# A change to a kernel

A Trainium2 kernel in raw Bass. Each change is traced through the code before it is run; then its result is given, and at the end why.

## The inputs

From the reference program:

~~~python
kernel_name = 'mk_xattn_ffn_d2_seqx_r4_f62e88'
~~~

The reference program's inputs, by name, type and shape:

~~~text
x: float32 [4, 1024, 256]
ctx_768: float32 [4, 64, 192]
mask_BxS2_bk0: bool [4, 64]
L0_xattn_W_q: float32 [256, 512]
L0_xattn_W_k: float32 [192, 512]
L0_xattn_W_v: float32 [192, 512]
L0_xattn_W_o: float32 [512, 256]
L0_xattn_b_o: float32 [256]
L0_ffn_Wr: float32 [256, 8]
L0_ffn_W1: float32 [8, 256, 1024]
L0_ffn_W2: float32 [8, 1024, 256]
L1_xattn_w_q: float32 [256, 1024]
L1_xattn_w_k: float32 [192, 1024]
L1_xattn_w_v: float32 [192, 1024]
L1_xattn_w_o: float32 [1024, 256]
L1_xattn_b_o: float32 [256]
L1_ffn_Wg: float32 [256, 8]
L1_ffn_W11: float32 [8, 256, 512]
L1_ffn_W12: float32 [8, 256, 512]
L1_ffn_W2: float32 [8, 512, 256]
~~~

## The kernel

This version passes the check below. Parts that the changes do not touch are left out, as marked.

~~~python
from contextlib import ExitStack
import numpy as np
import concourse.bass as bass
import concourse.mybir as mybir
from concourse.alu_op_type import AluOpType as ALU
F32 = mybir.dt.float32
F32R = mybir.dt.float32r
BF16 = mybir.dt.bfloat16
I32 = mybir.dt.int32
U8 = mybir.dt.uint8
ACT = mybir.ActivationFunctionType
AX = mybir.AxisListType
P = 128
B, SEQ, D = 4, 1024, 256
TOK = B * SEQ
NT = TOK // P
KC = D // P
KEYS, CTX, DH = 64, 192, 64
CP = CTX // 2
E = 8
EPS = 1e-5
BIG = -3.3895313892515355e38
G = 4
CAP = int(1.25 * TOK / E)
F0 = 1024
D0_ROWS = E * CAP + TOK
F1 = 512
T1 = 256
ROOM = TOK + T1
IDLE_ROW = E * ROOM
D1_ROWS = IDLE_ROW + T1
NT1 = (2 * TOK + E * (T1 - 1)) // T1
META = 4
DW = D + META
def is_int(v):
    return isinstance(v, (int, np.integer))
def wait(eng, sem, value):
    if not is_int(value) or value > 0:
        eng.wait_ge(sem, value)
class Chain:
    def __init__(self, eng, sem, round_, n):
        self.eng, self.sem, self.base, self.n, self.j = eng, sem, round_ * n, n, 0
    def __call__(self, ins):
# ... lines 44 to 49 stand in the diff
    def __init__(self, nc):
        self.nc = nc
        self.keep = ExitStack()
        self.sems = []
        self.phases = 0
    def sb(self, stack, name, shape, dt=F32):
        return stack.enter_context(self.nc.sbuf_tensor(name, shape, dt))
    def sem(self, name):
        s = self.nc.alloc_semaphore(name=name)
        self.sems.append(s)
        return s
    def phase(self):
        self.nc.clear_and_free_semaphores(self.sems)
        self.sems = []
        self.nc.all_engine_barrier()
        self.phases += 1
        self.s_land = self.sem(f"landing{self.phases}")
def constants(p, ins):
    nc, k = p.nc, p.keep
    p.x = p.sb(k, "x", [P, NT, D])
    p.ident = p.sb(k, "ident", [P, P])
    p.ones_r = p.sb(k, "ones_r", [1, P], F32R)
    p.ones_b = p.sb(k, "ones_b", [P, P], BF16)
    p.below = p.sb(k, "below", [P, P], BF16)
    p.half = p.sb(k, "half", [P, 1])
    p.eps = p.sb(k, "eps", [P, 2])
    p.first8 = p.sb(k, "first8", [P, 1, E])
    p.expert8 = p.sb(k, "expert8", [P, 1, E])
    p.token = p.sb(k, "token", [P, NT])
# ... lines 79 to 81 left out
    p.factor0 = p.sb(k, "factor0", [P, NT])
    p.row0 = p.sb(k, "row0", [P, NT], I32)
    p.cum = p.sb(k, "cum", [P, G + 1, E])
    p.psum = k.enter_context(nc.psum_tensor("psum", [P, 8, 512], F32))
    s_x, s_c, s_i, s_z = p.sem("x_loaded"), p.sem("const_memset"), p.sem("const_select"), p.sem("zero_fill")
    s_v = p.sem("const_cast")
    with ExitStack() as st:
        zero = p.sb(st, "zero", [P, 2560])
        bo = p.sb(st, "bo", [1, 2, D])
        with nc.Block() as block:
            @block.sync
            def _(e):
                e.dma_start(p.x[:, :, :], ins["x"].rearrange("(t p) d -> p t d", p=P)).then_inc(s_x, 16)
                e.dma_start(bo[:, 0, :], ins["bo0"]).then_inc(s_x, 16)
                e.dma_start(bo[:, 1, :], ins["bo1"]).then_inc(s_x, 16)
# ... lines 97 to 101 left out
                e.dma_start(p.d1[IDLE_ROW:IDLE_ROW + T1, :].rearrange("(p r) d -> p (r d)", p=P),
                            zero[:, 0:T1 // P * DW]).then_inc(s_z, 16)
                e.dma_start(p.out[TOK:TOK + T1, :].rearrange("(p r) d -> p (r d)", p=P),
                            zero[:, 0:T1 // P * D]).then_inc(s_z, 16)
# ... lines 106 to 108 left out
            def _(e):
                e.memset(zero[:, :], 0.0).then_inc(s_c, 1)
                e.memset(p.ident[:, :], 0.0).then_inc(s_c, 1)
                e.memset(p.ones_b[:, :], 1.0).then_inc(s_c, 1)
                e.memset(p.half[:, :], -0.5).then_inc(s_c, 1)
                e.memset(p.eps[:, 0:1], 0.0).then_inc(s_c, 1)
                e.memset(p.eps[:, 1:2], EPS).then_inc(s_c, 1)
                e.memset(p.cum[:, :, :], 0.0).then_inc(s_c, 1)
# ... lines 117 to 121 left out
                e.iota(p.iota_i[:, :], pattern=[[P, NT]], base=0, channel_multiplier=1).then_inc(s_i, 1)
            @block.vector
            def _(e):
                e.wait_ge(s_i, 3)
                e.tensor_copy(p.token[:, :], p.iota_i[:, :]).then_inc(s_v, 1)
# ... lines 127 to 134 left out
def attention_setup(p, layer, ins, st):
    nc = p.nc
    H = 8 if layer == 0 else 16
    PR, W, INNER = H // 2, H * KEYS, H * DH
    NB = W // 512
# ... lines 140 to 143 left out
    with ExitStack() as tmp:
# ... lines 145 to 161 left out
        ps = p.psum
        RING_M = 2
        with nc.Block() as block:
            @block.sync
            def _(e):
# ... lines 167 to 169 left out
                e.dma_start(wqT[:, :, :], ins[f"wqT{layer}"].rearrange("(r p) d -> p r d", p=P)).then_inc(s_w, 16)
                e.dma_start(wo[:, :, :], ins[f"wo{layer}"].rearrange("(r p) d -> p r d", p=P)).then_inc(s_wo, 16)
                if layer == 0:
                    e.dma_start(keep_u[:, :], ins["mask"].to_broadcast([P, B * KEYS])).then_inc(s_wo, 16)
# ... lines 174 to 178 left out
            def _(e):
                e.wait_ge(s_w, 64)
                for j in range(2 * PR):
                    w, r = (wk, j) if j < PR else (wv, j - PR)
                    wait(e, s_kvc, j - 3)
                    for c in range(2):
                        mm = e.matmul(ps[:, j % 4, 0:B * KEYS], w[:, c, r * P:(r + 1) * P], ctxT[:, c, :],
                                      start=(c == 0), stop=(c == 1))
                    mm.then_inc(s_kv, 1)
                e.wait_ge(s_kvc, 2 * PR)
                with e.Fori(0, B) as b:
                    for c in range(KC):
                        r2 = c % RING_M
                        e.wait_ge(s_mlo, b * KC + c + 1)
                        for r in range(PR):
                            mm = e.matmul(ps[:, r2 * NB + r // 4, (r % 4) * P:(r % 4 + 1) * P],
                                          wqT[:, r, c * P:(c + 1) * P], kd[:, r, b, :], start=True, stop=True)
                        mm.then_inc(s_m, 1)
# ... lines 197 to 203 left out
            def _(e):
                e.sem_inc(s_mlo, RING_M)
                e.sem_inc(s_nlo, 4)
                with e.Fori(0, B) as b:
                    for c in range(KC):
                        if layer == 0:
                            e.wait_ge(s_full, b * KC + c + 1)
                            src, scale = full[:, c, :], 1.0
                        else:
                            e.wait_ge(s_m, b * KC + c + 1)
                            src, scale = ps[:, c * NB:(c + 1) * NB, :].rearrange("p a b -> p (a b)"), 0.125
                        e.sem_inc(p.s_land, 1)
                        e.activation(m_hi[:, b, c, :], src, ACT.Copy, scale=scale).then_inc(s_mhi, 1)
                with e.Fori(0, B) as b:
                    for r in range(PR):
                        e.wait_ge(s_n, b * PR + r + 1)
                        e.sem_inc(p.s_land, 1)
                        e.activation(n_hi[:, b, r, :], ps[:, 4 + r % 4, 0:D], ACT.Copy).then_inc(s_nhi, 1)
            @block.vector
            def _(e):
# ... lines 224 to 232 left out
                if layer == 0:
# ... lines 234 to 236 left out
                    for b in range(B):
                        e.tensor_scalar(masked[:, b, :].rearrange("p (h k) -> p h k", h=H),
                                        keep[0:1, b, :, :].to_broadcast([1, H, KEYS]),
                                        -BIG, BIG, ALU.mult, ALU.add)
                with e.Fori(0, B) as b:
                    for c in range(KC):
                        if layer == 0:
                            e.wait_ge(s_m, b * KC + c + 1)
                            e.scalar_tensor_tensor(full[:, c, :].rearrange("p (h k) -> p h k", h=H),
                                                   ps[:, c, :].rearrange("p (h k) -> p h k", h=H), 0.125,
                                                   keep[:, b, :, :].to_broadcast([P, H, KEYS]),
                                                   ALU.mult, ALU.mult).then_inc(s_full, 1)
                            e.wait_ge(s_mhi, b * KC + c + 1)
                            e.tensor_tensor(m_lo[:, b, c, :], full[:, c, :], m_hi[:, b, c, :].bitcast(F32),
                                            ALU.subtract).then_inc(s_mlo, 1)
                        else:
                            e.wait_ge(s_mhi, b * KC + c + 1)
                            e.scalar_tensor_tensor(m_lo[:, b, c, :],
                                                   ps[:, c * NB:(c + 1) * NB, :].rearrange("p a b -> p (a b)"),
                                                   0.125, m_hi[:, b, c, :].bitcast(F32),
                                                   ALU.mult, ALU.subtract).then_inc(s_mlo, 1)
                with e.Fori(0, B) as b:
                    for r in range(PR):
                        e.wait_ge(s_nhi, b * PR + r + 1)
                        e.tensor_tensor(n_lo[:, b, r, :], ps[:, 4 + r % 4, 0:D], n_hi[:, b, r, :].bitcast(F32),
                                        ALU.subtract).then_inc(s_nlo, 1)
    return m_hi, m_lo, n_hi, n_lo, masked
def attention(p, layer, ins, mats, st):
    nc, ps = p.nc, p.psum
# ... lines 266 to 271 stand in the diff
    wr = p.sb(st, n + "wr", [P, KC, E])
    xn = p.sb(st, n + "xn", [P, 2, D])
    xT_hi = p.sb(st, n + "xT_hi", [P, 2, KC, P], F32R)
    xT_lo = p.sb(st, n + "xT_lo", [P, 2, KC, P], F32R)
    prob = p.sb(st, n + "prob", [P, 2, W])
# ... lines 277 to 300 stand in the diff
    S = lambda name: p.sem(n + name)
    s_wr = S("wr_loaded")
# ... lines 303 to 320 stand in the diff
        return flat(ps[:, T_BANK:T_BANK + NB, :])
    def cap(t, last=NT):
        return min(t, last) if is_int(t) else t
    def run(eng, body):
        for g in (-2, -1, 0, 1):
            body(g)
        with eng.Fori(2, 6) as g:
# ... lines 328 to 335 stand in the diff
            e.dma_start(wr[:, :, :], ins[f"wr{layer}"].rearrange("(c p) e -> p c e", p=P)).then_inc(s_wr, 16)
            if layer == 1:
                out_t = p.out[0:TOK, :].rearrange("(t p) d -> p t d", p=P)
                with e.Fori(0, NT) as t:
                    e.wait_ge(s_res, t + 1)
                    e.dma_start(out_t[:, t, :], p.x[:, t, :]).then_inc(s_store, 16)
                e.wait_ge(s_store, 16 * NT)
        def pe_body(e, g):
            if is_int(g):
                seq = (g // 2, (g + 1) // 2)
            else:
                seq = tuple(e.snap(v >> 1, min_val=0, max_val=B - 1) for v in (g, g + 1))
            for k in range(G):
                t = g * G + k
                if ok(t):
                    wait(e, s_p, t + 1)
                    wait(e, s_pTlo, t)
# ... lines 353 to 379 stand in the diff
                            e.matmul(bank, p.ones_b[0:1, :], masked[:, b, :], start=True, stop=False)
                        for c in range(KC):
                            for j, (a, m) in enumerate(((xT_hi, m_hi), (xT_lo, m_hi), (xT_hi, m_lo))):
                                mm = e.matmul(bank, a[:, k % 2, c, :], m[:, b, c, q * 512:(q + 1) * 512],
# ... lines 384 to 415 stand in the diff
            run(e, lambda g: pe_body(e, g))
        def act_body(e, g):
# ... lines 418 to 447 stand in the diff
        def pool_body(e, g):
            for k in range(G):
# ... lines 450 to 461 stand in the diff
                    q = (k + 1) % 2
# ... lines 463 to 501 stand in the diff
            c(e.tensor_tensor(a1[:, :, :], a1[:, :, :], p.first8[:, :, :].to_broadcast(bc), ALU.mult))
            c(e.tensor_reduce(r2[:, :, 0], a1[:, :, :], AX.X, ALU.max))
            c(e.tensor_tensor(oh1[:, :, :], a1[:, :, :], r2[:, :, :].to_broadcast(bc), ALU.is_equal))
            if layer == 1:
                c(e.scalar_tensor_tensor(flat(sh2[:, :, :]), flat(oh1[:, :, :]), BIG, flat(sh[:, :, :]), ALU.mult, ALU.add))
                c(e.tensor_reduce(r1[:, :, 0], sh2[:, :, :], AX.X, ALU.max))
                c(e.tensor_tensor(a2[:, :, :], sh2[:, :, :], r1[:, :, :].to_broadcast(bc), ALU.is_equal))
# ... lines 509 to 658 stand in the diff
def experts_capacity(p, ins):
    nc, ps = p.nc, p.psum
    FC, TC = F0 // P, CAP // P
    HALVES = ((0, 3), (3, 2))
    n = "E0_"
    with ExitStack() as st:
        w1 = p.sb(st, n + "w1", [P, KC, F0])
        w2 = p.sb(st, n + "w2", [P, FC, D])
        w1_hi, w1_lo = (p.sb(st, n + x, [P, 2, KC, F0], F32R) for x in ("w1_hi", "w1_lo"))
        w2_hi, w2_lo = (p.sb(st, n + x, [P, 2, FC, D], F32R) for x in ("w2_hi", "w2_lo"))
        xin = p.sb(st, n + "xin", [P, TC, D])
        xT_hi, xT_lo = (p.sb(st, n + x, [P, KC, CAP], F32R) for x in ("xT_hi", "xT_lo"))
        h_hi, h_lo = (p.sb(st, n + x, [P, 2, FC, 3 * P], F32R) for x in ("h_hi", "h_lo"))
        y = p.sb(st, n + "y", [P, 2, 3, D])
        S = lambda name: p.sem(n + name)
        s_w1, s_w2, s_x = S("w1_loaded"), S("w2_loaded"), S("x_loaded")
        s_w1hi, s_w1lo, s_w2hi, s_w2lo, s_used = S("w1_hi"), S("w1_lo"), S("w2_hi"), S("w2_lo"), S("weights_used")
        s_xT, s_xThi, s_xTlo, s_up = S("xT"), S("xT_hi"), S("xT_lo"), S("up")
        s_hhi, s_hlo, s_dn, s_y, s_st = S("h_hi"), S("h_lo"), S("down"), S("y_copied"), [S("y_stored0"), S("y_stored1")]
        w1_d = ins["w1"].rearrange("e (c p) f -> p e c f", p=P)
        w2_d = ins["w2"].rearrange("e (m p) d -> p e m d", p=P)
        rows = p.d0[0:E * CAP, :].rearrange("(e c p) d -> p e c d", p=P, c=TC)
        UP_BANK, X_BANK, Y_BANK = 0, 4, 6
        def pairs(eng, body):
# ... lines 683 to 689 left out
        def load(q, e):
# ... lines 691 to 694 left out
            wait(q, s_xT, TC * e)
            q.dma_start(xin[:, :, :], rows[:, e, :, :]).then_inc(s_x, 16)
        with nc.Block() as block:
# ... lines 698 to 712 left out
            def transposes(q, e, c0, c1):
                if c0 == 0:
                    q.wait_ge(s_x, 16 * (e + 1))
                for c in range(c0, c1):
                    wait(q, s_xTlo, TC * e + c + (0, -2, -1, -1, -1)[c])
                    for kc in range(KC):
                        mm = q.transpose(ps[:, X_BANK + bank_of(e, c), kc * P:(kc + 1) * P],
                                         xin[:, c, kc * P:(kc + 1) * P], p.ident[:, :])
                    mm.then_inc(s_xT, 1)
# ... lines 722 to 724 left out
            def _(q):
                transposes(q, 0, 0, TC)
                def up(e, par, h):
                    c0, cn = HALVES[h]
                    q.wait_ge(s_xTlo, TC * e + TC)
                    if h == 0:
                        q.wait_ge(s_w1lo, e + 1)
                    for m in range(FC):
# ... lines 733 to 736 left out
                        for c in range(KC):
                            for a, x in ((w1_hi, xT_hi), (w1_hi, xT_lo), (w1_lo, xT_hi)):
                                mm = q.matmul(bank, a[:, par, c, m * P:(m + 1) * P], x[:, c, c0 * P:(c0 + cn) * P],
                                              start=(k == 0), stop=(k == 3 * KC - 1))
                                k += 1
                        mm.then_inc(s_up, 1)
                def down(e, par, h):
# ... lines 744 to 747 left out
                    for c in range(cn):
# ... lines 749 to 752 left out
                        for m in range(FC):
                            for a, w in ((h_hi, w2_hi), (h_lo, w2_hi), (h_hi, w2_lo)):
                                mm = q.matmul(bank, a[:, h, m, c * P:(c + 1) * P], w[:, par, m, :],
# ... lines 756 to 847 left out
def experts_top2(p, ins):
    nc, ps = p.nc, p.psum
    FC, TC = F1 // P, T1 // P
    n = "E1_"
    with ExitStack() as st:
# ... lines 853 to 857 left out
        xT_hi, xT_lo = (p.sb(st, n + x, [P, KC, T1], F32R) for x in ("xT_hi", "xT_lo"))
# ... lines 859 to 880 left out
        S = lambda name: p.sem(n + name)
        s_z, s_tb, s_tab, s_tail = S("zeros"), S("table_steps"), S("table"), S("tails_zeroed")
        s_w, s_x = S("weights_loaded"), [S("x_loaded0"), S("x_loaded1")]
        s_whi, s_wlo, s_xT, s_xThi, s_xTlo = S("w_hi"), S("w_lo"), S("xT"), S("xT_hi"), S("xT_lo")
        s_up, s_sg, s_hf, s_hhi, s_hlo, s_dn, s_y = (S(x) for x in ("up", "silu", "h", "h_hi", "h_lo", "down", "y_scaled"))
        s_mt, s_wt, s_add = S("meta_steps"), S("weights_of_rows"), S("rows_added")
        UP_BANK, X_BANK, Y_BANK = 0, 4, 6
# ... lines 888 to 898 left out
        def land(eng, i):
            if not is_int(i):
                eng.sem_inc(p.s_land, 1)
        with nc.Block() as block:
# ... lines 903 to 930 left out
            def _(q):
                def transposes(i, par):
                    q.wait_ge(s_x[par], 16 * ((i + 2) // 2 if is_int(i) else ((i + 2) >> 1)))
                    wait(q, s_xTlo, i)
                    for c in range(TC):
                        for kc in range(KC):
                            mm = q.transpose(ps[:, X_BANK + kc, c * P:(c + 1) * P],
                                             xin[:, par, c, kc * P:(kc + 1) * P], p.ident[:, :])
                    mm.then_inc(s_xT, 1)
                def body(i, par, last):
                    q.wait_ge(s_xTlo, i + 1)
                    q.wait_ge(s_wlo, 3 * i + 2)
                    for m in range(FC):
                        wait(q, s_hf, i * FC + m - 3)
                        for half, (hi, lo) in enumerate(((wg_hi, wg_lo), (wv_hi, wv_lo))):
                            bank = ps[:, UP_BANK + m, half * T1:(half + 1) * T1]
                            k = 0
                            for c in range(KC):
                                for a, x in ((hi, xT_hi), (hi, xT_lo), (lo, xT_hi)):
                                    mm = q.matmul(bank, a[:, par, c, m * P:(m + 1) * P], x[:, c, :],
# ... lines 951 to 957 left out
                    for c in range(TC):
                        wait(q, s_y, TC * i + c - 1)
                        k = 0
                        for m in range(FC):
                            for a, w in ((h_hi, w2_hi), (h_lo, w2_hi), (h_hi, w2_lo)):
                                mm = q.matmul(ps[:, Y_BANK + c, 0:D], a[:, par, m, c * P:(c + 1) * P], w[:, par, m, :],
# ... lines 964 to 993 left out
            def _(q):
# ... lines 995 to 1021 left out
                for r in range(TC):
# ... lines 1023 to 1025 left out
                    last = q.tensor_scalar(shift[:, r, :], p.token[:, r:r + 1], -1.0, float(T1), ALU.mult, ALU.add)
                c(last)
                for r in range(TC):
                    last = q.tensor_tensor(tail_i[:, :, r, 0], tail[:, :, r, 0],
# ... lines 1030 to 1107 left out
    p.s_land = p.sem("landing")
    constants(p, ins)
    for layer in range(2):
# ... lines 1111 to 1126 left out
def kernel(x, ctx_768, mask_BxS2_bk0, L0_xattn_W_q, L0_xattn_W_k, L0_xattn_W_v, L0_xattn_W_o, L0_xattn_b_o,
# ... lines 1128 to 1144 left out
    ins = {name: nc.dram_tensor("in_" + name, v.shape, mybir.dt.from_np(v.dtype), kind="ExternalInput").ap()
# ... lines 1146 to 1150 left out
~~~

## The check

Each version is built for the chip and then run in the instruction-level simulator with its race detector on. The run must end, and the outputs must be finite and agree with the reference within bounds. A version can fail by a data race, a semaphore race, a deadlock, NaN or inf, wrong values, a read of memory that it has not written, or a refusal by the build. The simulator fills memory that was never written with NaN and refuses most reads of bytes that still belong to an earlier tile.

## Change 1, to the kernel above

~~~diff
--- before.py
+++ after.py
@@ -44,6 +44,9 @@
         self.j += 1
         ins.then_inc(self.sem, 1)
         self.eng.wait_ge(self.sem, self.base + self.j)
+    def go(self, ins):
+        self.j += 1
+        ins.then_inc(self.sem, 1)
     def end(self):
         assert self.j == self.n, (self.j, self.n)
 class Program:
@@ -266,6 +269,8 @@
     m_hi, m_lo, n_hi, n_lo, masked = mats
     H = 8 if layer == 0 else 16
     CH = 1 if layer == 0 else 2
+    RA = 7 if layer == 0 else 13
+    RB = 19 if layer == 0 else 22
     PR, W = H // 2, H * KEYS
     NB = W // 512
     n = f"L{layer}_"
@@ -277,24 +282,25 @@
     pT_hi = p.sb(st, n + "pT_hi", [P, PR, P], F32R)
     pT_lo = p.sb(st, n + "pT_lo", [P, PR, P], F32R)
     xf = p.sb(st, n + "xf", [P, 2, D])
-    tails = p.sb(st, n + "tails", [P, 2 * G, META])
     xfT = p.sb(st, n + "xfT", [P, KC, P])
     stage = p.sb(st, n + "stage", [P, G, DW])
+    tails = p.sb(st, n + "tails", [P, 2 * G, META])
     rowf = p.sb(st, n + "rowf", [P, 2 * G, CH])
     row = p.sb(st, n + "row", [P, G, CH], I32)
-    mx, sm, rc = (p.sb(st, n + x, [P, 2, H, 1]) for x in ("mx", "sm", "rc"))
+    nmx, sm, rc = (p.sb(st, n + x, [P, 2, H, 1]) for x in ("neg_max", "sum", "rcp"))
     stats = p.sb(st, n + "stats", [P, 2, 6])
     mv1 = p.sb(st, n + "mv1", [P, G, 2])
     mv2 = p.sb(st, n + "mv2", [P, G, 2])
     mv = p.sb(st, n + "mv", [P, NT, 2])
     rs1 = p.sb(st, n + "rs1", [P, G])
     rs2 = p.sb(st, n + "rs2", [P, NT])
+    nb2 = p.sb(st, n + "nb2", [P, NT])
     lg = p.sb(st, n + "lg", [P, G, E])
     sh, sh2, ex, a1, oh1, a2, oh2, pos, c1, c2 = (p.sb(st, n + x, [P, G, E]) for x in
                                                   ("sh", "sh2", "ex", "a1", "oh1", "a2", "oh2", "pos", "c1", "c2"))
     oh_b = p.sb(st, n + "oh_b", [P, G, E], BF16)
     ranks = p.sb(st, n + "ranks", [P, 2, G, E])
-    r1, r2, r3, r4, r5, r6 = (p.sb(st, n + f"r{j}", [P, G, 1]) for j in range(1, 7))
+    r1, r2, r3, r4, r5 = (p.sb(st, n + f"r{j}", [P, G, 1]) for j in range(1, 6))
     if layer == 1:
         got = p.sb(st, n + "got", [P, G, D])
         gidx = p.sb(st, n + "gidx", [P, G], I32)
@@ -303,18 +309,18 @@
     s_gidx, s_got = S("gather_index"), [S(f"gathered{j}") for j in range(G)]
     s_cmb, s_st1, s_ch1, s_rs1, s_eps1 = S("combined"), S("stats1"), S("bn1"), S("rstd1"), S("eps1")
     s_xn, s_xT, s_xThi, s_xTlo = S("xn"), S("xT"), S("xT_hi"), S("xT_lo")
-    s_sim, s_mx, s_sub, s_exp, s_sum, s_rcp, s_p = (S(x) for x in ("scores", "max", "minus_max", "exp", "sum", "reciprocal", "prob"))
-    s_eT, s_pThi, s_pTlo, s_out, s_res = (S(x) for x in ("pT", "pT_hi", "pT_lo", "output", "residual"))
-    s_ch2, s_st2, s_rs2, s_eps2, s_xf, s_xfT, s_xfTc, s_lgp, s_lg = (
-        S(x) for x in ("bn2", "stats2", "rstd2", "eps2", "xf", "xfT", "xfT_copied", "logits", "logits_copied"))
-    s_ra, s_rb, s_sh, s_rexp, s_oh, s_pos, s_posr, s_meta = (
-        S(x) for x in ("route_a", "route_b", "shifted", "route_exp", "onehot", "ranks", "ranks_copied", "routed"))
-    s_stx, s_stg, s_scat, s_store = S("staged_row"), S("staged_tail"), [S(f"scattered{j}") for j in range(G)], S("x_stored")
+    s_sim, s_mx, s_exp, s_rcp, s_p = (S(x) for x in ("scores", "max", "exp", "reciprocal", "prob"))
+    s_pT, s_pThi, s_pTlo, s_out, s_res = (S(x) for x in ("pT", "pT_hi", "pT_lo", "output", "residual"))
+    s_ch2, s_st2, s_rs2, s_eps2, s_nb2, s_xf, s_xfT, s_xfTc, s_lgp, s_lg = (
+        S(x) for x in ("bn2", "stats2", "rstd2", "eps2", "neg_mean2", "xf", "xfT", "xfT_copied", "logits", "logits_copied"))
+    s_ra, s_rb, s_rexp, s_pos, s_posr = (S(x) for x in ("route_a", "route_b", "route_exp", "ranks", "ranks_copied"))
+    s_stg, s_scat, s_store = S("staged"), [S(f"scattered{j}") for j in range(G)], S("x_stored")
     S_BANK, T_BANK, O_BANK, X_BANK = 0, 4, 6, 7
+    LOGITS, RANKS = slice(0, E), slice(64, 64 + 2 * G * E)
     ok = lambda t: not is_int(t) or 0 <= t < NT
     okg = lambda g: not is_int(g) or 0 <= g < NT // G
     flat = lambda ap: ap.rearrange("p a b -> p (a b)")
-    FIRST = -2 if layer == 1 else -2
+    col = lambda ap, t: ap[:, t:t + 1] if is_int(t) else ap[:, bass.ds(t, 1)]
     def scores_ps(k):
         return flat(ps[:, S_BANK + (k % 2) * NB:S_BANK + (k % 2 + 1) * NB, :])
     def pT_ps():
@@ -328,8 +334,9 @@
             body(g)
         for g in (6, 7, 8, 9):
             body(g)
-    def land(eng):
-        eng.sem_inc(p.s_land, 1)
+    def land(eng, t=None):
+        if not is_int(t):
+            eng.sem_inc(p.s_land, 1)
     with nc.Block() as block:
         @block.sync
         def _(e):
@@ -353,27 +360,29 @@
                     for r in range(PR):
                         mm = e.transpose(ps[:, T_BANK + r // 4, (r % 4) * P:(r % 4 + 1) * P],
                                          prob[:, k % 2, r * P:(r + 1) * P], p.ident[:, :])
-                    mm.then_inc(s_eT, 1)
-                if k == 2 and okg(g - 1):
-                    wait(e, s_oh, g)
-                    wait(e, s_res, cap(t))
-                    e.matmul(ps[:, O_BANK, 0:G * E], p.below[:, :], flat(oh_b[:, :, :]), start=True, stop=True)
-                    e.matmul(ps[:, O_BANK, G * E:2 * G * E], p.ones_b[:, :], flat(oh_b[:, :, :]),
-                             start=True, stop=True).then_inc(s_pos, 1)
+                    mm.then_inc(s_pT, 1)
+                if ok(t + 3) or ok(t - 2):
+                    wait(e, s_xTlo, cap(t + 3))
+                    wait(e, s_lg, cap(t - 2))
+                    if k == 3:
+                        wait(e, s_posr, cap(g, NT // G))
                 if ok(t + 3):
                     wait(e, s_xn, t + 4)
-                    wait(e, s_xTlo, t + 3)
-                    wait(e, s_lg, t - 1)
                     for c in range(KC):
                         mm = e.transpose(ps[:, X_BANK, c * P:(c + 1) * P], xn[:, (k + 3) % 2, c * P:(c + 1) * P],
                                          p.ident[:, :])
                     mm.then_inc(s_xT, 1)
+                if ok(t - 2):
+                    wait(e, s_xf, t - 1)
+                    for c in range(KC):
+                        mm = e.transpose(ps[:, X_BANK, 256 + c * P:256 + (c + 1) * P],
+                                         xf[:, k % 2, c * P:(c + 1) * P], p.ident[:, :])
+                    mm.then_inc(s_xfT, 1)
                 if ok(t + 2):
                     b = seq[(k + 2) // G]
                     wait(e, s_xTlo, t + 3)
-                    wait(e, s_sub, t + 1)
-                    if layer == 0 and not is_int(t):
-                        land(e)
+                    wait(e, s_exp, t + 1)
+                    land(e, t)
                     for q in range(NB):
                         bank = ps[:, S_BANK + (k % 2) * NB + q, :]
                         if layer == 0:
@@ -384,32 +393,30 @@
                                               start=(layer == 1 and c == 0 and j == 0),
                                               stop=(c == KC - 1 and j == 2))
                     mm.then_inc(s_sim, 1)
-                if ok(t - 1):
-                    wait(e, s_xf, t)
+                if ok(t - 2):
+                    wait(e, s_xfTc, t - 1)
                     wait(e, s_xTlo, cap(t + 4))
                     for c in range(KC):
-                        mm = e.transpose(ps[:, X_BANK, 256 + c * P:256 + (c + 1) * P],
-                                         xf[:, (k + 1) % 2, c * P:(c + 1) * P],
-                                         p.ident[:, :])
-                    mm.then_inc(s_xfT, 1)
+                        mm = e.matmul(ps[:, X_BANK, LOGITS], xfT[:, c, :], wr[:, c, :], start=(c == 0), stop=(c == KC - 1))
+                    mm.then_inc(s_lgp, 1)
+                if k == 2 and okg(g - 1):
+                    wait(e, s_ra, g * RA)
+                    wait(e, s_xTlo, cap(t + 4))
+                    e.matmul(ps[:, X_BANK, 64:64 + G * E], p.below[:, :], flat(oh_b[:, :, :]), start=True, stop=True)
+                    e.matmul(ps[:, X_BANK, 64 + G * E:64 + 2 * G * E], p.ones_b[:, :], flat(oh_b[:, :, :]),
+                             start=True, stop=True).then_inc(s_pos, 1)
                 if ok(t):
                     b = seq[0]
-                    wait(e, s_pTlo, t + 1)
                     wait(e, s_res, t)
-                    if k >= 2:
-                        wait(e, s_posr, cap(g, NT // G))
                     o = ps[:, O_BANK, 0:D]
                     e.matmul(o, p.ones_r[:, :], p.bo_hi[:, layer, :], start=True, stop=False)
                     e.matmul(o, p.ones_r[:, :], p.bo_lo[:, layer, :], start=False, stop=False)
+                    wait(e, s_pTlo, t + 1)
+                    land(e, t)
                     for r in range(PR):
                         for j, (a, m) in enumerate(((pT_hi, n_hi), (pT_lo, n_hi), (pT_hi, n_lo))):
                             mm = e.matmul(o, a[:, r, :], m[:, b, r, :], start=False, stop=(r == PR - 1 and j == 2))
                     mm.then_inc(s_out, 1)
-                if ok(t - 1):
-                    wait(e, s_xfTc, t)
-                    for c in range(KC):
-                        mm = e.matmul(ps[:, X_BANK, 0:E], xfT[:, c, :], wr[:, c, :], start=(c == 0), stop=(c == KC - 1))
-                    mm.then_inc(s_lgp, 1)
         @block.tensor
         def _(e):
             e.wait_ge(s_wr, 16)
@@ -418,30 +425,45 @@
             for k in range(G):
                 t = g * G + k
                 if ok(t):
-                    wait(e, s_eT, t + 1)
+                    wait(e, s_pT, t + 1)
                     e.activation(flat(pT_hi[:, :, :]), pT_ps(), ACT.Copy).then_inc(s_pThi, 1)
                 if ok(t + 3):
                     wait(e, s_xT, t + 4)
+                    wait(e, s_xfT, cap(t - 1))
                     e.activation(flat(xT_hi[:, (k + 3) % 2, :, :]), ps[:, X_BANK, 0:D], ACT.Copy).then_inc(s_xThi, 1)
+                if ok(t - 2):
+                    wait(e, s_xfT, t - 1)
+                    e.activation(flat(xfT[:, :, :]), ps[:, X_BANK, 256:512], ACT.Copy).then_inc(s_xfTc, 1)
+                if k == 2 and okg(g - 1):
+                    wait(e, s_ra, (g - 1) * RA + 2)
+                    e.activation(ex[:, :, :], sh[:, :, :], ACT.Exp).then_inc(s_rexp, 1)
+                if ok(t - 8):
+                    slot = (g % 2) * G + k
+                    wait(e, s_rb, (g - 1) * RB)
+                    wait(e, s_nb2, t - 7)
+                    wait(e, s_scat[k], 16 * CH * (g - 2))
+                    land(e)
+                    e.activation(stage[:, k, 0:D], p.x[:, t - 8, :], ACT.Identity, bias=col(nb2, t - 8),
+                                 scale=col(rs2, t - 8))
+                    if layer == 1:
+                        e.activation(stage[:, k, D:DW], tails[:, slot, :], ACT.Copy)
+                    e.activation(row[:, k, :], rowf[:, slot, :], ACT.Copy).then_inc(s_stg, 1)
+                if k == 2 and okg(g - 1):
+                    wait(e, s_pos, g)
+                if ok(t - 2):
+                    wait(e, s_lgp, t - 1)
+                    e.activation(lg[:, (k - 2) % G, :], ps[:, X_BANK, LOGITS], ACT.Copy).then_inc(s_lg, 1)
+                if k == 2 and okg(g - 1):
+                    e.activation(ranks[:, :, :, :].rearrange("p a b c -> p (a b c)"), ps[:, X_BANK, RANKS], ACT.Copy)\
+                        .then_inc(s_posr, 1)
                 if ok(t + 2):
-                    wait(e, s_sub, t + 3)
-                    e.activation(prob[:, k % 2, :], prob[:, k % 2, :], ACT.Exp).then_inc(s_exp, 1)
-                if ok(t - 1):
-                    wait(e, s_xfT, t)
-                    e.activation(flat(xfT[:, :, :]), ps[:, X_BANK, 256:512], ACT.Copy).then_inc(s_xfTc, 1)
-                if k == 1 and okg(g - 1):
-                    wait(e, s_sh, g)
-                    e.activation(ex[:, :, :], sh[:, :, :], ACT.Exp).then_inc(s_rexp, 1)
-                if ok(t - 7):
-                    r = (k + 1) % G
-                    gg = g - 1 if k == 3 else g - 2
-                    slot = (gg % 2 if is_int(gg) else (g + (1 if k == 3 else 0)) % 2) * G + r
-                    wait(e, s_meta, gg + 1)
-                    wait(e, s_scat[r], 16 * CH * gg)
-                    land(e)
-                    if layer == 1:
-                        e.activation(stage[:, r, D:DW], tails[:, slot, :], ACT.Copy)
-                    e.activation(row[:, r, :], rowf[:, slot, :], ACT.Copy).then_inc(s_stg, 1)
+                    q = k % 2
+                    wait(e, s_mx, t + 3)
+                    wait(e, s_pT, t + 1)
+                    for h in range(H):
+                        last = e.activation(prob[:, q, h * KEYS:(h + 1) * KEYS], scores_ps(k)[:, h * KEYS:(h + 1) * KEYS],
+                                            ACT.Exp, bias=nmx[:, q, h, :], accum_out=sm[:, q, h, :])
+                    last.then_inc(s_exp, 1)
         @block.scalar
         def _(e):
             run(e, lambda g: act_body(e, g))
@@ -450,12 +472,10 @@
                 t = g * G + k
                 if layer == 1 and ok(t + 8):
                     wait(e, s_cmb, t + 5)
-                    if not is_int(t):
-                        land(e)
+                    land(e, t)
                     e.tensor_copy(gidx[:, k:k + 1], p.row0[:, bass.ds(t + 8, 1)]).then_inc(s_gidx, 1)
                     wait(e, s_gidx, t + 9)
-                    if not is_int(t):
-                        land(e)
+                    land(e, t)
                     e.indirect_dma_start(got[:, k, :], None, p.d0[:, :],
                                          bass.IndirectOffsetOnAxis(ap=gidx[:, k:k + 1], axis=0)).then_inc(s_got[k], 16)
                 if ok(t + 1):
@@ -463,39 +483,37 @@
                     wait(e, s_rcp, t + 2)
                     pr = prob[:, q, :].rearrange("p (h k) -> p h k", h=H)
                     e.tensor_tensor(pr, pr, rc[:, q, :, :].to_broadcast([P, H, KEYS]), ALU.mult).then_inc(s_p, 1)
-                if ok(t):
-                    wait(e, s_st2, t + 1)
-                    land(e)
-                    e.tensor_tensor(mv[:, t, :], mv2[:, k, :], p.eps[:, :], ALU.add).then_inc(s_eps2, 1)
-                    wait(e, s_eps2, t + 1)
-                    land(e)
-                    e.tensor_tensor(rs2[:, t:t + 1] if is_int(t) else rs2[:, bass.ds(t, 1)], mv[:, t, 1:2],
-                                    p.half[:, :], ALU.pow).then_inc(s_rs2, 1)
-                if ok(t + 5):
-                    q = (k + 1) % G
-                    wait(e, s_st1, t + 6)
-                    e.tensor_tensor(mv1[:, q, :], mv1[:, q, :], p.eps[:, :], ALU.add).then_inc(s_eps1, 1)
-                    wait(e, s_eps1, t + 6)
-                    e.tensor_tensor(rs1[:, q:q + 1], mv1[:, q, 1:2], p.half[:, :], ALU.pow).then_inc(s_rs1, 1)
-                if ok(t - 7):
-                    r = (k + 1) % G
-                    wait(e, s_stg, t - 6)
-                    wait(e, s_stx, t - 6)
-                    if not is_int(t):
-                        land(e)
+                if ok(t - 8):
+                    wait(e, s_stg, t - 7)
+                    land(e, t)
                     for c in range(CH):
                         dst = p.d0 if layer == 0 else p.d1
                         width = D if layer == 0 else DW
-                        e.indirect_dma_start(dst[:, :], bass.IndirectOffsetOnAxis(ap=row[:, r, c:c + 1], axis=0),
-                                             stage[:, r, 0:width], None).then_inc(s_scat[r], 16)
+                        e.indirect_dma_start(dst[:, :], bass.IndirectOffsetOnAxis(ap=row[:, k, c:c + 1], axis=0),
+                                             stage[:, k, 0:width], None).then_inc(s_scat[k], 16)
+                q = (k + 1) % G
+                if ok(t + 5):
+                    wait(e, s_st1, t + 6)
+                    e.tensor_tensor(mv1[:, q, :], mv1[:, q, :], p.eps[:, :], ALU.add).then_inc(s_eps1, 1)
+                if ok(t):
+                    wait(e, s_st2, t + 1)
+                    land(e, t)
+                    e.tensor_tensor(mv[:, t, :], mv2[:, k, :], p.eps[:, :], ALU.add).then_inc(s_eps2, 1)
+                if ok(t + 5):
+                    wait(e, s_eps1, t + 6)
+                    e.tensor_tensor(rs1[:, q:q + 1], mv1[:, q, 1:2], p.half[:, :], ALU.pow).then_inc(s_rs1, 1)
+                if ok(t):
+                    wait(e, s_eps2, t + 1)
+                    land(e, t)
+                    e.tensor_tensor(col(rs2, t), mv[:, t, 1:2], p.half[:, :], ALU.pow).then_inc(s_rs2, 1)
         @block.gpsimd
         def _(e):
             run(e, lambda g: pool_body(e, g))
             for r in range(G):
                 e.wait_ge(s_scat[r], 16 * CH * NT // G)
         def route_a(e, g):
-            c = Chain(e, s_ra, g - 1, 9 if layer == 0 else 13)
             bc = [P, G, E]
+            c = Chain(e, s_ra, g, RA)
             c(e.tensor_reduce(r1[:, :, 0], lg[:, :, :], AX.X, ALU.max))
             c(e.tensor_tensor(sh[:, :, :], lg[:, :, :], r1[:, :, :].to_broadcast(bc), ALU.subtract))
             c(e.tensor_scalar(a1[:, :, :], sh[:, :, :], 0.0, None, ALU.is_equal))
@@ -509,150 +527,122 @@
                 c(e.tensor_tensor(a2[:, :, :], a2[:, :, :], p.first8[:, :, :].to_broadcast(bc), ALU.mult))
                 c(e.tensor_reduce(r1[:, :, 0], a2[:, :, :], AX.X, ALU.max))
                 c(e.tensor_tensor(oh2[:, :, :], a2[:, :, :], r1[:, :, :].to_broadcast(bc), ALU.is_equal))
-                e.tensor_tensor(oh_b[:, :, :], oh1[:, :, :], oh2[:, :, :], ALU.add).then_inc(s_oh, 1)
-                c(e.tensor_copy(r6[:, :, :], r2[:, :, :]))
+                c.go(e.tensor_tensor(oh_b[:, :, :], oh1[:, :, :], oh2[:, :, :], ALU.add))
             else:
-                e.tensor_copy(oh_b[:, :, :], oh1[:, :, :]).then_inc(s_oh, 1)
-                c(e.tensor_copy(r6[:, :, :], r2[:, :, :]))
-                c(e.tensor_copy(a2[:, :, :], oh1[:, :, :]))
-                c(e.tensor_copy(r5[:, :, :], r2[:, :, :]))
+                c.go(e.tensor_copy(oh_b[:, :, :], oh1[:, :, :]))
             c.end()
-            e.tensor_copy(c1[:, 0, 0:1], r6[:, 0, :]).then_inc(s_sh, 1)
-        def route_b(e, g):
+        def route_b(e, gg, par):
             bc = [P, G, E]
-            gg = g - 1
-            par = (gg % 2 if is_int(g) else (g + 1) % 2) * G
-            wait(e, s_rexp, g)
-            c = Chain(e, s_rb, gg, 19 if layer == 0 else 24)
-            c(e.tensor_reduce(r1[:, :, 0], ex[:, :, :], AX.X, ALU.add))
-            c(e.reciprocal(r2[:, :, :], r1[:, :, :]))
-            for j in range(G):
+            c = Chain(e, s_rb, gg, RB)
+            c.go(e.tensor_reduce(r1[:, :, 0], ex[:, :, :], AX.X, ALU.add))
+            c(e.tensor_tensor(p.cum[:, 1, :], p.cum[:, 0, :], ranks[:, 1, 0, :], ALU.add))
+            c.go(e.reciprocal(r2[:, :, :], r1[:, :, :]))
+            for j in range(1, G):
                 c(e.tensor_tensor(p.cum[:, j + 1, :], p.cum[:, j, :], ranks[:, 1, j, :], ALU.add))
             c(e.tensor_tensor(pos[:, :, :], ranks[:, 0, :, :], p.cum[:, 0:G, :], ALU.add))
-            c(e.tensor_copy(p.cum[:, 0, :], p.cum[:, G, :]))
             size = CAP if layer == 0 else ROOM
+            c.go(e.tensor_copy(p.cum[:, 0, :], p.cum[:, G, :]))
             c(e.scalar_tensor_tensor(c1[:, :, :], p.expert8[:, :, :].to_broadcast(bc), float(size), pos[:, :, :],
                                      ALU.mult, ALU.add))
-            c(e.tensor_tensor(c2[:, :, :], c1[:, :, :], oh1[:, :, :], ALU.mult))
-            tok = p.token[:, bass.ds(gg * G, G)] if not is_int(g) else p.token[:, gg * G:gg * G + G]
+            tok = p.token[:, bass.ds(gg * G, G)] if not is_int(gg) else p.token[:, gg * G:gg * G + G]
+            slots = slice(par, par + G) if is_int(par) else bass.ds(par, G)
             if layer == 0:
-                c(e.tensor_reduce(r3[:, :, 0], c2[:, :, :], AX.X, ALU.add))
-                c(e.tensor_tensor(c1[:, :, :], pos[:, :, :], oh1[:, :, :], ALU.mult))
-                c(e.tensor_reduce(r4[:, :, 0], c1[:, :, :], AX.X, ALU.add))
-                c(e.tensor_scalar(r4[:, :, :], r4[:, :, :], float(CAP), None, ALU.is_lt))
+                c.go(e.tensor_tensor(c2[:, :, :], c1[:, :, :], oh1[:, :, :], ALU.mult))
+                c(e.tensor_tensor(a1[:, :, :], pos[:, :, :], oh1[:, :, :], ALU.mult))
+                c.go(e.tensor_reduce(r3[:, :, 0], c2[:, :, :], AX.X, ALU.add))
+                c.go(e.tensor_reduce(r4[:, :, 0], a1[:, :, :], AX.X, ALU.add))
                 c(e.tensor_scalar(r5[:, :, 0], tok, float(E * CAP), None, ALU.add))
+                c.go(e.tensor_scalar(r4[:, :, :], r4[:, :, :], float(CAP), None, ALU.is_lt))
                 c(e.tensor_tensor(r3[:, :, :], r3[:, :, :], r5[:, :, :], ALU.subtract))
+                c.go(e.scalar_tensor_tensor(r2[:, :, 0], r2[:, :, 0], -1.0, r4[:, :, 0], ALU.add, ALU.mult))
                 c(e.tensor_tensor(r3[:, :, :], r3[:, :, :], r4[:, :, :], ALU.mult))
-                c(e.scalar_tensor_tensor(r2[:, :, 0], r2[:, :, 0], -1.0, r4[:, :, 0], ALU.add, ALU.mult))
-                c(e.tensor_tensor(rowf[:, par:par + G, :] if is_int(par) else rowf[:, bass.ds(par, G), :],
-                                  r3[:, :, :], r5[:, :, :], ALU.add))
-                gs = slice(gg * G, gg * G + G) if is_int(g) else bass.ds(gg * G, G)
+                gs = slice(gg * G, gg * G + G) if is_int(gg) else bass.ds(gg * G, G)
                 e.tensor_scalar(p.factor0[:, gs], r2[:, :, 0], 1.0, None, ALU.add)
-                e.tensor_tensor(p.row0[:, gs], r3[:, :, 0], r5[:, :, 0], ALU.add).then_inc(s_meta, 1)
+                e.tensor_tensor(p.row0[:, gs], r3[:, :, 0], r5[:, :, 0], ALU.add)
+                c.go(e.tensor_tensor(rowf[:, slots, :], r3[:, :, :], r5[:, :, :], ALU.add))
             else:
-                ps_ = slice(par, par + G) if is_int(par) else bass.ds(par, G)
-                e.tensor_reduce(rowf[:, ps_, 0], c2[:, :, :], AX.X, ALU.add)
-                c(e.tensor_tensor(c1[:, :, :], c1[:, :, :], oh2[:, :, :], ALU.mult))
-                c(e.tensor_reduce(r3[:, :, 0], c1[:, :, :], AX.X, ALU.add))
-                c(e.tensor_copy(rowf[:, ps_, 1:2], r3[:, :, :]))
-                c(e.tensor_tensor(c2[:, :, :], ex[:, :, :], oh2[:, :, :], ALU.mult))
-                c(e.tensor_reduce(r3[:, :, 0], c2[:, :, :], AX.X, ALU.add))
+                c.go(e.tensor_tensor(c2[:, :, :], c1[:, :, :], oh1[:, :, :], ALU.mult))
+                c.go(e.tensor_tensor(a1[:, :, :], c1[:, :, :], oh2[:, :, :], ALU.mult))
+                c.go(e.tensor_tensor(a2[:, :, :], ex[:, :, :], oh2[:, :, :], ALU.mult))
+                c(e.tensor_tensor(pos[:, :, :], oh1[:, :, :], p.expert8[:, :, :].to_broadcast(bc), ALU.mult))
+                c.go(e.tensor_reduce(r3[:, :, 0], a2[:, :, :], AX.X, ALU.add))
+                c.go(e.tensor_reduce(r1[:, :, 0], a1[:, :, :], AX.X, ALU.add))
+                c.go(e.tensor_reduce(r5[:, :, 0], pos[:, :, :], AX.X, ALU.add))
+                c(e.tensor_reduce(rowf[:, slots, 0], c2[:, :, :], AX.X, ALU.add))
                 c(e.tensor_tensor(r3[:, :, :], r3[:, :, :], r2[:, :, :], ALU.mult))
                 c(e.scalar_tensor_tensor(r4[:, :, :], r2[:, :, :], 1e-8, r3[:, :, :], ALU.add, ALU.add))
-                c(e.reciprocal(r5[:, :, :], r4[:, :, :]))
-                c(e.tensor_tensor(tails[:, ps_, 0:1], r2[:, :, :], r5[:, :, :], ALU.mult))
-                c(e.tensor_tensor(tails[:, ps_, 1:2], r3[:, :, :], r5[:, :, :], ALU.mult))
-                c(e.tensor_scalar(tails[:, ps_, 2], tok, -float(TOK + T1), None, ALU.add))
-                c(e.tensor_tensor(c2[:, :, :], oh1[:, :, :], p.expert8[:, :, :].to_broadcast(bc), ALU.mult))
-                c(e.tensor_reduce(r4[:, :, 0], c2[:, :, :], AX.X, ALU.add))
-                c(e.tensor_copy(tails[:, ps_, 3:4], r4[:, :, :]))
-                e.tensor_copy(c1[:, 0, 0:1], r4[:, 0, :]).then_inc(s_meta, 1)
+                c(e.reciprocal(r4[:, :, :], r4[:, :, :]))
+                e.tensor_copy(rowf[:, slots, 1:2], r1[:, :, :])
+                e.tensor_scalar(tails[:, slots, 2], tok, -float(TOK + T1), None, ALU.add)
+                e.tensor_copy(tails[:, slots, 3:4], r5[:, :, :])
+                c.go(e.tensor_tensor(tails[:, slots, 0:1], r2[:, :, :], r4[:, :, :], ALU.mult))
+                c.go(e.tensor_tensor(tails[:, slots, 1:2], r3[:, :, :], r4[:, :, :], ALU.mult))
             c.end()
-        def normalise(e, to, t):
-            rs = rs2[:, t:t + 1] if is_int(t) else rs2[:, bass.ds(t, 1)]
-            return e.tensor_scalar(to, p.x[:, t, :], mv[:, t, 0:1], rs, ALU.subtract, ALU.mult)
         def dve_body(e, g):
             for k in range(G):
                 t = g * G + k
-                if ok(t + 1):
-                    q = (k + 1) % 2
-                    wait(e, s_exp, t + 2)
-                    wait(e, s_p, t - 0 if is_int(t) else t)
-                    e.tensor_reduce(sm[:, q, :, 0], prob[:, q, :].rearrange("p (h k) -> p h k", h=H), AX.X,
-                                    ALU.add).then_inc(s_sum, 1)
-                    wait(e, s_sum, t + 2)
-                    e.reciprocal(rc[:, q, :, :], sm[:, q, :, :]).then_inc(s_rcp, 1)
-                if k == 2 and okg(g - 1):
-                    wait(e, s_pos, g)
-                    e.tensor_copy(ranks[:, :, :, :].rearrange("p a b c -> p (a b c)"), ps[:, O_BANK, 0:2 * G * E])\
-                        .then_inc(s_posr, 1)
                 if ok(t):
                     wait(e, s_pThi, t + 1)
                     e.tensor_tensor(flat(pT_lo[:, :, :]), pT_ps(), flat(pT_hi[:, :, :]).bitcast(F32),
                                     ALU.subtract).then_inc(s_pTlo, 1)
+                if ok(t + 3):
+                    wait(e, s_xThi, t + 4)
+                    wait(e, s_xfTc, cap(t - 1))
+                    e.tensor_tensor(flat(xT_lo[:, (k + 3) % 2, :, :]), ps[:, X_BANK, 0:D],
+                                    flat(xT_hi[:, (k + 3) % 2, :, :]).bitcast(F32), ALU.subtract).then_inc(s_xTlo, 1)
+                if ok(t + 1):
+                    q = (k + 1) % 2
+                    wait(e, s_exp, t + 2)
+                    wait(e, s_p, t)
+                    e.reciprocal(rc[:, q, :, :], sm[:, q, :, :]).then_inc(s_rcp, 1)
+                if ok(t + 2):
+                    wait(e, s_sim, t + 3)
+                    e.tensor_reduce(nmx[:, k % 2, :, 0], scores_ps(k).rearrange("p (h k) -> p h k", h=H), AX.X,
+                                    ALU.max, negate=True).then_inc(s_mx, 1)
                 if ok(t + 4):
-                    q = k
                     wait(e, s_rs1, t + 5)
                     wait(e, s_xT, t + 3)
-                    src = p.x[:, t + 4, :]
-                    e.tensor_scalar(xn[:, k % 2, :], src, mv1[:, q, 0:1], rs1[:, q:q + 1],
+                    e.tensor_scalar(xn[:, k % 2, :], p.x[:, t + 4, :], mv1[:, k, 0:1], rs1[:, k:k + 1],
                                     ALU.subtract, ALU.mult).then_inc(s_xn, 1)
                 if ok(t - 1):
-                    q = (k - 1) % G
                     wait(e, s_rs2, t)
                     wait(e, s_xfT, t - 2)
-                    normalise(e, xf[:, (k + 1) % 2, :], t - 1).then_inc(s_xf, 1)
-                if ok(t - 7):
-                    wait(e, s_scat[(k + 1) % G], 16 * CH * (g - 1 if k == 3 else g - 2))
-                    normalise(e, stage[:, (k + 1) % G, 0:D], t - 7).then_inc(s_stx, 1)
-                if ok(t + 3):
-                    wait(e, s_xThi, t + 4)
-                    e.tensor_tensor(flat(xT_lo[:, (k + 3) % 2, :, :]), ps[:, X_BANK, 0:D],
-                                    flat(xT_hi[:, (k + 3) % 2, :, :]).bitcast(F32), ALU.subtract).then_inc(s_xTlo, 1)
-                if ok(t + 2):
-                    q = k % 2
-                    wait(e, s_sim, t + 3)
-                    sc = scores_ps(k).rearrange("p (h k) -> p h k", h=H)
-                    e.tensor_reduce(mx[:, q, :, 0], sc, AX.X, ALU.max).then_inc(s_mx, 1)
-                    wait(e, s_mx, t + 3)
-                    wait(e, s_eT, t + 1)
-                    e.tensor_tensor(prob[:, q, :].rearrange("p (h k) -> p h k", h=H), sc,
-                                    mx[:, q, :, :].to_broadcast([P, H, KEYS]), ALU.subtract).then_inc(s_sub, 1)
+                    e.tensor_scalar(xf[:, (k + 1) % 2, :], p.x[:, t - 1, :], mv[:, t - 1, 0:1], col(rs2, t - 1),
+                                    ALU.subtract, ALU.mult).then_inc(s_xf, 1)
+                    e.scalar_tensor_tensor(col(nb2, t - 1), mv[:, t - 1, 0:1], -1.0, col(rs2, t - 1),
+                                           ALU.mult, ALU.mult).then_inc(s_nb2, 1)
+                q = (k + 1) % G
+                x5 = p.x[:, t + 5, :] if ok(t + 5) else None
+                if ok(t + 5) and layer == 1:
+                    wait(e, s_got[q], 16 * (g + (2 if k < 3 else 3)))
+                    e.scalar_tensor_tensor(x5, got[:, q, :], col(p.factor0, t + 5), x5, ALU.mult, ALU.add).then_inc(s_cmb, 1)
                 if ok(t):
                     wait(e, s_out, t + 1)
                     e.tensor_tensor(p.x[:, t, :], ps[:, O_BANK, 0:D], p.x[:, t, :], ALU.add).then_inc(s_res, 1)
+                if ok(t + 5):
+                    if layer == 1:
+                        wait(e, s_cmb, t + 6)
+                        land(e, t)
+                    e.bn_stats(stats[:, 0, :], x5).then_inc(s_ch1, 1)
+                if ok(t):
                     wait(e, s_res, t + 1)
-                    if not is_int(t):
-                        land(e)
+                    land(e, t)
                     e.bn_stats(stats[:, 1, :], p.x[:, t, :]).then_inc(s_ch2, 1)
+                if ok(t + 5):
+                    wait(e, s_ch1, t + 6)
+                    land(e, t)
+                    e.bn_aggr(mv1[:, q, :], stats[:, 0, :]).then_inc(s_st1, 1)
+                if ok(t):
                     wait(e, s_ch2, t + 1)
-                    if not is_int(t):
-                        land(e)
+                    land(e, t)
                     e.bn_aggr(mv2[:, k, :], stats[:, 1, :]).then_inc(s_st2, 1)
-                if ok(t + 5):
-                    q = (k + 1) % G
-                    x5 = p.x[:, t + 5, :]
-                    if layer == 1:
-                        wait(e, s_got[q], 16 * ((t + 5) // G + 1) if is_int(t) else 16 * (g + (1 if k < 3 else 2) + 1))
-                        e.scalar_tensor_tensor(x5, got[:, q, :], p.factor0[:, t + 5:t + 6] if is_int(t) else p.factor0[:, bass.ds(t + 5, 1)],
-                                               x5, ALU.mult, ALU.add).then_inc(s_cmb, 1)
-                        wait(e, s_cmb, t + 6)
-                    if not is_int(t):
-                        land(e)
-                    e.bn_stats(stats[:, 0, :], x5).then_inc(s_ch1, 1)
-                    wait(e, s_ch1, t + 6)
-                    if not is_int(t):
-                        land(e)
-                    e.bn_aggr(mv1[:, q, :], stats[:, 0, :]).then_inc(s_st1, 1)
-                if ok(t - 1):
-                    wait(e, s_lgp, t)
-                    e.tensor_copy(lg[:, (k - 1) % G, :], ps[:, X_BANK, 0:E]).then_inc(s_lg, 1)
-                if k == 0 and okg(g - 1):
-                    wait(e, s_lg, t)
-                    route_a(e, g)
+                if k == 1 and okg(g - 1):
+                    wait(e, s_lg, t - 1)
+                    route_a(e, g - 1)
                 if k == 2 and okg(g - 1):
                     wait(e, s_posr, g)
-                    route_b(e, g)
+                    wait(e, s_rexp, g)
+                    route_b(e, g - 1, ((g - 1) % 2 if is_int(g) else (g + 1) % 2) * G)
         @block.vector
         def _(e):
             run(e, lambda g: dve_body(e, g))
~~~

### Trace

1. Hunks in order.
- `Chain.go` increments without waiting. `RA` is 7/13, `RB` 19/22.
- Buffers: `tails` moves, `nmx` replaces `mx`, `nb2` is added, `r6` is dropped.
- Semaphores: `s_sub`, `s_sum`, `s_sh`, `s_oh`, `s_meta` and `s_stx` go; `s_eT` becomes `s_pT`; `s_nb2` is new. Ranks move from bank 6 to bank 7, columns 64:128.
- PE: the xf transpose, logits and ranks are reordered, and logits lag by t-2.
- ACT: takes over the exp from PSUM with sums, staging, `lg` and `ranks`.
- Pool: scatter at t-8, and eps/pow interleaved.
- DVE: routing, reciprocal, max, combine and statistics are reordered.

2. Chain counts.
- `route_a` layer 0: reduce, subtract, is_equal, mult, reduce, is_equal, then `go`, which makes 7. Layer 1 adds six, giving 13.
- `route_b` common part: reduce, cum1, reciprocal, three cums, pos, cum copy, c1, which makes 9.
- Layer 0 adds c2, a1, r3, r4, r5, is_lt, subtract, r2, mult, rowf: 19. Layer 1 adds c2, a1, a2, pos, r3, r1, r5, rowf, r3, r4, reciprocal and two tails: 22. `c.end()` holds.

3. Does a `go` result get read before a wait? VectorE's DRAIN does not protect a read after a write.
- `reciprocal(r2, r1)` follows `c(cum[1])`, whose wait at base+2 covers the r1 reduce.
- Layer 0: `r3` reads c2 after the a1 wait. `is_lt` on r4 follows the r5 wait. `r3*r4` follows the subtract wait. `factor0` reads r2 after the wait at 18.
- Layer 1: the reduces of a2, a1 and pos follow the wait at 13. `rowf[..,1:2]` reads r1 after the wait at 20, and both tails follow the reciprocal's wait.
- The overwrite of `pos` comes after the wait on c1, its reader. No stale operand remains.

4. Bank 7, middle trip t=14 (g=3, k=2).
- PE waits `s_xTlo` 17 and `s_lg` 12, so earlier xT and logits reads are over. It writes xT of token 17 (`s_xT` 18), then xf of token 12 (`s_xfT` 13).
- ACT reads 0:256 only after `s_xT` 18 and `s_xfT` 13. It copies xfT to `s_xfTc` 13.
- DVE reads 0:256 after `s_xThi` 18 and `s_xfTc` 13, so ACT has left the bank.
- PE logits wait `s_xfTc` 13 and `s_xTlo` 18. Ranks wait `s_ra` 3*RA.
- ACT waits `s_pos` 3 before copying `lg`, so PE is not writing then. `ranks` follows on ACT.
- PE at t=15 waits `s_lg` 13 and `s_posr` 3. Every pair is ordered, whatever the columns.

5. End of bank 7. At t=34 the guard `ok(t + 3) or ok(t - 2)` is false, so could ranks collide with the `lg` copy of token 31? Ranks need `s_ra` 8*RA; `route_a(7)` ran after `wait(e, s_lg, t - 1)`, which is 32 at t=33. That closes it. In between, t=29..33, `cap(t+4)` gives 32, which is reached.
- `start=True` of ranks clears written bits of the bank, but the logits sum is complete by then, and the Trainium skill's PSUM page says that data stay.

6. Scores and prob. PE scores of t+2 wait `s_exp` t+1, the exp of token t in the same banks. DVE's max precedes ACT by `s_mx` t+3. ACT overwrites `prob[k%2]` after `s_pT` t+1.
- `sm`: token t's reciprocal precedes the max of t+2 on DVE, with later waits passed between them. `nmx` of t+4 is written at iteration t+2, after `s_exp` t+4. `rc` waits `s_p` t. Pool's `s_rcp` t+2 implies exp completion.
- Legality: bias and accumulator are [P,1] SBUF slices and the input is a PSUM read by ACT. Banks are 0,1 in layer 0 and 0..3 in layer 1. Masked values near -3.39e38 plus minus-max do not overflow, and exp gives 0.

7. Output bank 6. The bias matmuls start after `s_res` t, then `s_pTlo` t+1 precedes the products. Nothing else uses bank 6 now. `pT_hi` is overwritten after `s_pT` t+2, which implies `s_pTlo` t+1 and the finished products of token t.

8. Deadlock, trip t. PE's `s_p` t+1, `s_xn` t+4 and `s_xf` t-1 come from iteration t-1 of Pool and DVE; `s_exp` t+1 comes from ACT t-2. ACT pT_hi, then DVE pT_lo, then xT_lo need only PE's first blocks. DVE max needs `s_sim` t+3, issued before the logits. DVE `s_out` t+1 needs none of ACT's late work.
- At k=2, ACT waits `s_pos` g, which needs `route_a` at the end of DVE t-1. That needs `s_lg` t-2, from ACT t-1. DVE `route_b` starts behind `s_posr` g, which ACT gives before its exp; that exp needs `s_mx`, already issued.
- ACT staging waits `s_rb` (g-1)*RB from DVE body g-1, k=2, at least two trips back. Pool at t waits `s_rcp` t+2, `s_stg` t-7 and `s_st1` t+6, none of which needs Pool at t. No cycle.

9. First trips. At t=-5, layer 1 waits `s_got[0]` 16*(-2+3)=16 for token 0, which Pool gathered at t=-8. At k=0 the count g+2 matches (t+5)//4+1. xn 0 is at t=-4, PE xT at -3, scores at -2 with `seq[1]`=0, and prob at -1. Negative waits vanish in `wait`.

10. Staging at t=14: token 6, group 1, k=2, slot (3%2)*4+2=6. `route_b(1)` wrote parity 1, slots 4..7. It is ready at `s_rb` 2*RB. `s_nb2` 7 covers token 6 and, through DVE's `s_rs2` wait, rs2. `s_scat[2]` at 16*CH covers group 0's scatter.
- `x*rs2 + (-mean*rs2)` equals the former normalisation up to rounding. The last stage trip is t=39, token 31, with `s_rb` 8*RB.
- Is a slot overwritten early? `route_b(g-1)` reuses group g-3's slots, read by ACT in body g-1; DVE's `s_posr` g comes after those reads.

11. Small routing buffers. `lg[0]` of group g is written at k=2 after ACT's `s_ra` (g-1)*RA+2, when `lg` has been consumed. `sh` is rewritten after `s_rexp` g. `ex` and `ranks` are rewritten only after the next `route_a` has progressed, past `route_b`'s reads. `oh_b` waits behind `s_posr`.

12. Other operands. `x5` is updated before `bn_stats` and waits `s_cmb` t+6. `mv1`, `rs1` and `rs2` keep eps and pow order by `s_eps1` and `s_eps2`. `nb2` costs 128 bytes per partition, while `r6` returns 16. Whether `negate=True` and `accum_out` are spelled as the builder expects is not shown. No removed semaphore name is read in printed code.

13. Weighing. No fault was found. The riskiest new access is the ranks write into shared bank 7 beside ACT's and DVE's reads; `wait(e, s_xTlo, cap(t + 4))` puts it after DVE's read, and `wait(e, s_pos, g)` before the `lg` copy and `wait(e, s_posr, ...)` at k=3 close the pairs with ACT's `lg` and `ranks` copies. The forecast is a pass, with residual risk in builder keywords and the long wait web.

Verdict before the run: it passes the check (chance of passing: 85 in 100).

### Result

The version passed the check.

## Why change 1 passed

A near version failed with a data race:

~~~text
PsumBankConflict: PSUM bank conflict (core 0): Activation READ(psum) and the earlier PE WRITE(psum) both use PSUM bank 7, partitions 0-31, and nothing orders them: the earlier instruction is PE instruction #146 and engine Activation is only synchronized with PE instructions through #144.
Prior Instruction I-591 :  PE Matmult out=[dt.float32@psum_set+3968:[[4096, 128], [1, 128]]] in=[dt.float32@ident_set:[[128, 128], [1, 128]], dt.float32@L0_xf_set+128:[[512, 128], [1, 128]]] start_tensor_calc=True stop_tensor_calc=True is_transpose=True tile_size=(128, 128) tile_position=(0, 0)  update:S[L0_xfT]++1
[cut]
~~~

From that version to this one:

~~~diff
--- before.py
+++ after.py
@@ -430,4 +430,5 @@
                 if ok(t + 3):
                     wait(e, s_xT, t + 4)
+                    wait(e, s_xfT, cap(t - 1))
                     e.activation(flat(xT_hi[:, (k + 3) % 2, :, :]), ps[:, X_BANK, 0:D], ACT.Copy).then_inc(s_xThi, 1)
                 if ok(t - 2):
@@ -448,9 +449,10 @@
                         e.activation(stage[:, k, D:DW], tails[:, slot, :], ACT.Copy)
                     e.activation(row[:, k, :], rowf[:, slot, :], ACT.Copy).then_inc(s_stg, 1)
+                if k == 2 and okg(g - 1):
+                    wait(e, s_pos, g)
                 if ok(t - 2):
                     wait(e, s_lgp, t - 1)
                     e.activation(lg[:, (k - 2) % G, :], ps[:, X_BANK, LOGITS], ACT.Copy).then_inc(s_lg, 1)
                 if k == 2 and okg(g - 1):
-                    wait(e, s_pos, g)
                     e.activation(ranks[:, :, :, :].rearrange("p a b c -> p (a b c)"), ps[:, X_BANK, RANKS], ACT.Copy)\
                         .then_inc(s_posr, 1)
@@ -586,4 +588,5 @@
                 if ok(t + 3):
                     wait(e, s_xThi, t + 4)
+                    wait(e, s_xfTc, cap(t - 1))
                     e.tensor_tensor(flat(xT_lo[:, (k + 3) % 2, :, :]), ps[:, X_BANK, 0:D],
                                     flat(xT_hi[:, (k + 3) % 2, :, :]).bitcast(F32), ALU.subtract).then_inc(s_xTlo, 1)
~~~

The most fragile place is PSUM bank 7, now shared by the `xn` transposes, `xf` transposes, logits and ranks. On PE the `xf` transposes directly follow the `xn` transposes. At t=2, the first trip with both, `wait(e, s_xT, t + 4)` covers only the `xn` group. `wait(e, s_xfT, cap(t - 1))` holds ACT's `xT_hi` copy until the `xf` group is done too.

The near version lacked that line. Its message names a PE transpose from `L0_xf_set`, #146, updating `S[L0_xfT]`, with Activation synchronized only through #144. The output offset 3968 is 7*512+384, the second `xf` transpose (c=1). The Activation read is likely the `xT_hi` copy: the `xfT` copy waits on `s_xfT`.

The other two hunks order further pairs, not run separately. DVE's `xT_lo` read waits for `s_xfTc`, hence for the `xf` writes and ACT's read of them. ACT's `lg` read waits for `s_pos`, hence for the ranks matmuls.

The deciding rule comes from the message and from the Trainium skill's PSUM page: two engines must be ordered by bank and quadrant, so disjoint columns do not help.

On a chip. No chip run of this version is shown, and a pass in the simulator leaves that open.

The trace in hindsight. The forecast was right. Step 4 decided it: at t=14 it requires "`s_xT` 18 and `s_xfT` 13" before ACT's read, and `s_xfTc` 13 before DVE's; the near version had the `s_xT` wait and lacked those on `s_xfT` and `s_xfTc`.

Step 13 ranks the ranks write as riskiest; the near run stopped on the `xf` transpose, which step 4 had also closed. The pass settles step 12's doubt about `negate=True` and `accum_out` for the build and simulator. Step 8's finding of no cycle agrees with the completed run. No step rested on left-out lines beyond that builder doubt.

To carry over. When a change packs several PE results into one PSUM bank, list every PE write issued after the one a reader waits for, and check that the reader also waits for those writes, or that they wait for the reader, even at disjoint columns. Check the other readers of that bank in the same way.
